# A change to a kernel

A Trainium2 kernel in raw Bass. Each change is traced through the code before it is run; then its result is given, and at the end why.

## The inputs

From the reference program:

~~~python
kernel_name = 'mk_gnn_resnorm_d4_gnn_r32_96f92c'
~~~

The reference program's inputs, by name, type and shape:

~~~text
x: float32 [50000, 128]
src: int32 [25000]
dst: int32 [25000]
edge_attr_128: float32 [25000, 128]
L0_gnn_W: float32 [128, 128]
L0_gnn_b: float32 [128]
L0_gnn_gamma: float32 [128]
L0_gnn_beta: float32 [128]
L1_gnn_weight: float32 [128, 128]
L1_gnn_bias: float32 [128]
L2_gnn_Wq: float32 [128, 128]
L2_gnn_bq: float32 [128]
L2_gnn_Wk: float32 [128, 128]
L2_gnn_bk: float32 [128]
L2_gnn_Wv: float32 [128, 128]
L2_gnn_bv: float32 [128]
L2_gnn_Wo: float32 [128, 128]
L2_gnn_bo: float32 [128]
L2_gnn_Wc: float32 [128, 8]
L2_gnn_bc: float32 [8]
L2_gnn_W1: float32 [128, 512]
L2_gnn_b1: float32 [512]
L2_gnn_W2: float32 [512, 128]
L2_gnn_b2: float32 [128]
L2_gnn_g1: float32 [128]
L2_gnn_be1: float32 [128]
L2_gnn_g2: float32 [128]
L2_gnn_be2: float32 [128]
L3_gnn_W: float32 [128, 128]
L3_gnn_b: float32 [128]
L3_gnn_alpha: float32 []
L3_gnn_gamma: float32 [128]
L3_gnn_beta: float32 [128]
~~~

## The kernel

This version passes the check below. Parts that the changes do not touch are left out, as marked.

~~~python
from contextlib import ExitStack
import concourse.bass as bass
from concourse import mybir
F32 = mybir.dt.float32
BF16 = mybir.dt.bfloat16
I32 = mybir.dt.int32
ALU = mybir.AluOpType
ACT = mybir.ActivationFunctionType
AX = mybir.AxisListType
P = 128
D = 128
N = 50000
E = 25000
NH = 8
HD = D // NH
T = 200
EP = T * P
TB = 100
GT = 4
EG = T // GT
NJ = 8
NG = N // (P * NJ)
TAILP = (N - NG * P * NJ) // NJ
NCOL = (NG + 1) * NJ
# ... lines 25 to 28 left out
def after(n, k=1):
# ... lines 30 to 35 left out
    def sb(self, stack, name, shape, dt=F32):
        return stack.enter_context(self.nc.sbuf_tensor(name, shape, dt))
    def ps(self, stack, name, shape, dt=F32):
        return stack.enter_context(self.nc.psum_tensor(name, shape, dt))
# ... lines 40 to 50 left out
        rows = k.sb(st, "ids_rows_i", [TB, 2, 2, P], I32)
# ... lines 52 to 62 left out
        stored = k.sem(st, "ids_stored")
# ... lines 64 to 158 left out
        table = [k.ps(st, f"cnt_table{a}", [P, 512]) for a in range(2)]
# ... lines 160 to 216 left out
def paced(eng, k, sem, value):
    eng.wait_ge(sem, value)
    eng.sem_inc(k.paces, 1)
def rank_phase(k):
    nc = k.nc
    with ExitStack() as st:
        row_b = k.sb(st, "rank_row_b", [P, 2, 2, GT * P])
# ... lines 224 to 234 left out
        rank = k.sb(st, "rank_rank", [P, 2 * GT], I32)
        load_s = k.sb(st, "rank_payload_slot", [P, 2 * GT, 4], I32)
        table = k.ps(st, "rank_table", [P, 512])
        look = [k.ps(st, f"rank_look{b}", [P, 2, 512]) for b in range(2)]
# ... lines 239 to 246 stand in the diff
            @block.sync
            def _(sp):
                with sp.Fori(0, EG // 2) as i:
                    for u in range(2):
                        g = i * 2 + u
                        sp.wait_ge(s["row_free"], after(g))
# ... lines 253 to 257 left out
            def _(pool):
                nc.gpsimd.iota(eid[:, :], pattern=[[P, T]], base=0, channel_multiplier=1).then_inc(s["numbered"], 1)
                with pool.Fori(0, EG // 2) as i:
                    for u in range(2):
                        paced(pool, k, s["ranked"], after(i * 2 + u, GT))
                        for j in range(GT):
                            q = u * GT + j
                            nc.gpsimd.indirect_dma_start(
# ... lines 266 to 272 stand in the diff
                dve.wait_ge(s["numbered"], 1)
                nc.vector.memset(load4[:, :, 3], 0)
                nc.vector.tensor_copy(load4[:, :, 2], eid[:, :])
                for a in range(2):
                    nc.vector.tensor_copy(load4[:, :, a], k.id_col[:, 0, a, :]).then_inc(s["filled"], 1)
                dve.wait_ge(s["filled"], 2)
                dve.sem_inc(s["row_free"], 2)
# ... lines 280 to 301 left out
                        dve.sem_inc(s["row_free"], 1)
# ... lines 303 to 365 left out
        same = k.sb(st, tag + "_same", [P, T])
# ... lines 367 to 440 left out
def segment_sum_phase(k, order, table, width, index, dest, tag, weigh, project=None, bias=None):
    nc = k.nc
    with ExitStack() as st:
        rows = k.sb(st, tag + "_rows", [P, 2, GT, width])
        index_s = k.sb(st, tag + "_index", [P, 2, GT], I32)
        last_s = k.sb(st, tag + "_last", [P, 2, GT], I32)
        row_b = k.sb(st, tag + "_row_b", [P, 2, GT, P])
        same = k.sb(st, tag + "_same", [P, 2, GT, P])
        cross = k.sb(st, tag + "_cross", [P, 2, GT, P])
        vals = k.sb(st, tag + "_vals", [P, 2, GT, D]) if weigh else rows
        sums = k.sb(st, tag + "_sums", [P, 2, GT, D])
        acc = [k.ps(st, f"{tag}_acc{j}", [P, 512]) for j in range(GT)]
        if project is not None:
            turned_sb = k.sb(st, tag + "_turned_sb", [P, 2, GT, P])
            sent = k.sb(st, tag + "_sent", [P, 2, GT, D])
            pt = [k.ps(st, f"{tag}_pt{u}", [P, GT, P]) for u in range(2)]
            pp = [k.ps(st, f"{tag}_pp{u}", [P, GT, D]) for u in range(2)]
        else:
            sent = sums
        names = ["index", "rows_free", "row_ready0", "row_ready1", "row_free", "masks", "masks_free",
# ... lines 461 to 469 stand in the diff
            @block.sync
            def _(sp):
                with sp.Fori(0, EG // 2) as i:
                    for u in range(2):
                        g = i * 2 + u
                        sp.wait_ge(s["row_free"], after(g))
# ... lines 476 to 479 left out
            def _(pool):
                pool.sem_inc(s["sent_free"], 2)
                with pool.Fori(0, EG // 2) as i:
                    for u in range(2):
# ... lines 484 to 490 left out
                        for j in range(GT):
                            nc.gpsimd.indirect_dma_start(
                                out=rows[:, u, j, :], out_offset=None, in_=table,
                                in_offset=bass.IndirectOffsetOnAxis(ap=index_s[:, u, j:j + 1], axis=0))\
                                .then_inc(s[f"got{u}"], 16)
                    for u in range(2):
                        paced(pool, k, s["project_copied" if project is not None else "copied"],
                              after(i * 2 + u) if project is not None else after(i * 2 + u, GT) + 1)
                        for j in range(GT):
                            nc.gpsimd.indirect_dma_start(
                                out=dest, out_offset=bass.IndirectOffsetOnAxis(ap=last_s[:, u, j:j + 1], axis=0),
# ... lines 502 to 508 stand in the diff
                nc.vector.memset(sums[:, 1, GT - 1, :], 0.0).then_inc(s["start"], 1)
                dve.wait_ge(s["start"], 1)
                dve.sem_inc(s["row_free"], 2)
                if weigh:
                    dve.sem_inc(s["rows_free"], 2)
                with dve.Fori(0, EG // 2) as i:
                    for u in range(2):
# ... lines 516 to 518 left out
                        cols = [c[:, bass.ds(g * GT, GT)].unsqueeze(2).broadcast_to([P, GT, P])
                                for c in (order.id_col, order.prev_col)]
                        nc.vector.tensor_tensor(same[:, u, :, :], row_b[:, u, :, :], cols[0], ALU.is_equal)
                        nc.vector.tensor_tensor(cross[:, u, :, :], row_b[:, u, :, :], cols[1],
# ... lines 523 to 529 stand in the diff
                            dve.sem_inc(s["rows_free"], 1)
            @block.scalar
            def _(act):
                act.sem_inc(s["copied"], 1)
                with act.Fori(0, EG // 2) as i:
                    for u in range(2):
                        g = i * 2 + u
                        for j in range(GT):
                            if j == 0:
                                act.wait_ge(s["sent_free"], after(g))
# ... lines 540 to 550 left out
            def _(pe):
# ... lines 552 to 555 left out
                with pe.Fori(0, EG // 2) as i:
                    for u in range(2):
                        g = i * 2 + u
                        pe.wait_ge(s["masks"], after(g))
# ... lines 560 to 566 stand in the diff
                            before = sums[:, u, j - 1, :] if j else sums[:, 1 - u, GT - 1, :]
                            pe.wait_ge(s["copied"], g * GT + j + 1)
                            mm = nc.tensor.matmul(acc[j][:, 0:D], cross[:, u, j, :], before, start=False, stop=True)
                            mm.then_inc(s["summed"], 1)
                        pe.wait_ge(s["summed"], after(g, GT))
# ... lines 572 to 574 left out
                        if project is not None:
                            pe.wait_ge(s["copied"], after(g, GT) + 1)
# ... lines 577 to 588 left out
        stored = k.sem(st, "zero_stored")
# ... lines 590 to 601 left out
    def __init__(self, id_row, id_col, prev_col, last_idx, payload=None, eid=None, cap_own=None, cap_far=None,
                 last_cap=None):
        self.id_row, self.id_col, self.prev_col, self.last_idx = id_row, id_col, prev_col, last_idx
        self.payload, self.eid, self.cap_own, self.cap_far, self.last_cap = payload, eid, cap_own, cap_far, last_cap
class Chain:
    def __init__(self, eng, sem, steps):
        self.eng, self.sem, self.steps = eng, sem, steps
    def begin(self, n):
        self.n, self.count = n, 0
    def link(self, ins):
        self.count += 1
        ins.then_inc(self.sem, 1)
# ... lines 614 to 627 stand in the diff
        for m in (most, most + 1):
# ... lines 629 to 635 stand in the diff
    return table[at, :].rearrange("(p j) d -> p j d", p=p)
class Linear:
    def __init__(self, k, st, tag, weight, bias=None, cols=NJ, out=None, spare=None):
        self.k, self.weight, self.bias, self.cols = k, weight, bias, cols
# ... lines 640 to 644 left out
        self.copied = k.sem(st, tag + "_copied")
        self.made = k.sem(st, tag + "_made")
        self.free = k.sem(st, tag + "_free")
# ... lines 648 to 674 left out
    def __init__(self, k, st, tag, cols=NJ, eps=EPS, factor=1.0, slots=2):
# ... lines 676 to 737 left out
        self.free = k.sem(st, tag + "_free")
# ... lines 739 to 743 left out
    def load(self, sp, n, i, u, p):
        sp.wait_ge(self.free, n + 1)
        sp.dma_start(self.x[0:p, u, :, :], node_rows(self.k.x, n, p)).then_inc(self.ready[u], 16)
        sp.dma_start(self.agg[0:p, u, :, :], node_rows(self.k.agg, n, p)).then_inc(self.ready[u], 16)
# ... lines 748 to 775 left out
        acc = k.ps(st, "mom_acc", [P, 512])
# ... lines 777 to 842 left out
                pe.sem_inc(s["summed"], 1)
# ... lines 844 to 857 left out
        got = k.sem(st, "const_got")
# ... lines 859 to 912 left out
                def store(what, c, rows):
                    def stage(n, i, u, p):
                        sp.wait_ge(s["normed" if c == 0 else "scaled"], n + 1)
                        sp.dma_start(node_rows(k.layer1, n, p, 2 * D)[:, :, c * D:(c + 1) * D], rows[0:p, u, :, :])\
                          .then_inc(s[f"{what}_stored{u}"], 16)
                    return stage
# ... lines 919 to 932 left out
                dve.sem_inc(s["reduced"], 1)
# ... lines 934 to 948 left out
                def reduce(n, i, u, p):
                    dve.wait_ge(s["squared"], n + 1)
                    nc.vector.tensor_reduce(length[0:p, u, 0, :],
                                            square[0:p, :, :].rearrange("p j (h d) -> p (j h) d", h=NH), AX.X,
                                            ALU.add).then_inc(s["reduced"], 1)
# ... lines 954 to 1015 left out
        ends = k.sb(st, "rs_ends", [P, 2, T])
# ... lines 1017 to 1068 left out
def exchange_phase(k, tag):
    nc = k.nc
    with ExitStack() as st:
        part = k.sb(st, tag + "_part", [TB, 2, 2, D])
        total = k.sb(st, tag + "_total", [TB, 2, 2, D])
        ps = [k.ps(st, f"{tag}_ps{a}", [P, 2, D]) for a in range(2)]
        s = {x: k.sem(st, f"{tag}_{x}") for x in ("got", "made", "out", "put")}
        with nc.Block() as block:
# ... lines 1077 to 1093 left out
            def _(pe):
                pe.wait_ge(s["got"], 64)
                for a in range(2):
                    for out in range(2):
                        for b in range(2):
                            last = nc.tensor.matmul(ps[a][0:TB, out, :], k.handed[:, a, b, out * TB:(out + 1) * TB],
# ... lines 1100 to 1349 stand in the diff
CE = CT * P
Q = NH * CH
# ... lines 1352 to 1359 left out
        ps = k.ps(st, "aw_ps", [P, 512])
# ... lines 1361 to 1385 left out
def scores_phase(k, o):
    nc = k.nc
    C = 2 * GT
    with ExitStack() as st:
        rows = k.sb(st, "sc_rows", [P, 2, C, 2 * D])
        index_s = k.sb(st, "sc_index", [P, 2, 2, GT], I32)
# ... lines 1392 to 1398 left out
        terms = k.sb(st, "sc_terms", [P, GT, D])
        dots = k.sb(st, "sc_dots", [P, GT, NH])
# ... lines 1401 to 1404 left out
        names = ["index", "free", "attr0", "attr1", "attr_tail", "attr_free", "added", "normed", "turned", "copied",
# ... lines 1406 to 1413 stand in the diff
            @block.sync
            def _(sp):
                edge_attr = k.a["edge_attr_128"]
                def put(g, i, u):
# ... lines 1418 to 1445 left out
            def _(pool):
                with pool.Fori(0, EG // 2) as i:
                    for u in range(2):
# ... lines 1449 to 1453 left out
                        for c in range(2):
                            for j in range(GT):
                                nc.gpsimd.indirect_dma_start(
                                    out=rows[:, u, c * GT + j, :], out_offset=None, in_=k.layer1,
                                    in_offset=bass.IndirectOffsetOnAxis(ap=index_s[:, u, c, j:j + 1], axis=0))\
                                    .then_inc(k.gathered[u], 16)
            @block.vector
            def _(dve):
                norm.prepare(dve)
                nc.vector.memset(attr[:, :, :, :], 0.0).then_inc(s["cleared"], 1)
                dve.wait_ge(s["cleared"], 1)
# ... lines 1465 to 1471 stand in the diff
                    dve.sem_inc(s["free"], 1)
# ... lines 1473 to 1475 left out
                def score(g, i, u):
                    dve.wait_ge(s["query"], g + 1)
                    nc.vector.tensor_tensor(terms[:, :, :], query[:, :, :], out_ps[1][:, :, :],
                                            ALU.mult).then_inc(s["product"], 1)
                    dve.wait_ge(s["product"], g + 1)
# ... lines 1481 to 1498 left out
                def values(g, i, u):
                    act.wait_ge(s["made"], g + 2)
                    act.wait_ge(s["scored"], g + 1)
                    nc.scalar.activation(query[:, :, :], out_ps[0][:, :, :], ACT.Copy).then_inc(s["query"], 1)
                    act.wait_ge(s["value_free"], g + 1)
                    nc.scalar.activation(value[:, u, :, :], out_ps[2][:, :, :], ACT.Copy).then_inc(s["value"], 1)
                act.sem_inc(s["copied"], 1)
# ... lines 1506 to 1553 left out
        def sb(name, shape, dt=F32):
            return k.sb(st, "sm_" + name, shape, dt)
# ... lines 1556 to 1560 left out
        score = sb("score", [Q, CE])
        p = sb("p", [Q, CE])
        run = sb("run", [Q, 2, CE])
# ... lines 1564 to 1569 left out
        end_ps = k.ps(st, "sm_end_ps", [P, 512])
# ... lines 1571 to 1602 left out
                    v.tensor_copy(score[:, kt * P:(kt + 1) * P], t_ps[0:Q, kt % 4, :]).then_inc(s["copied"], 1)
# ... lines 1604 to 1698 left out
                    nc.tensor.transpose(end_ps[0:1, 0:Q], col[:, 0:1], k.ident[0:Q, 0:Q]).then_inc(s["ends"], 1)
# ... lines 1700 to 1711 left out
        rows = k.sb(st, "fill_rows", [P, NJ, D])
        load_constants(k, [(rows[:, j, :], row.partition_broadcast(P)) for j in range(NJ)])
        stored = k.sem(st, "fill_stored")
# ... lines 1715 to 1727 left out
        def sb(name, shape):
            return k.sb(st, "tf_" + name, shape)
# ... lines 1730 to 1732 left out
        both = sb("both", [P, 2, NJ, 2 * D])
# ... lines 1734 to 1756 left out
                def load(n, i, u, p):
                    sp.wait_ge(s["free"], n + 1)
                    sp.dma_start(both[0:p, u, :, :], node_rows(k.layer1, n, p, 2 * D)).then_inc(s[f"ready{u}"], 16)
# ... lines 1760 to 1762 left out
                def store(n, i, u, p):
                    sp.wait_ge(s["x3_made"], n + 3)
                    sp.dma_start(node_rows(k.x3, n, p), x3[0:p, u, :, :]).then_inc(s[f"stored{u}"], 16)
# ... lines 1766 to 1777 left out
                def freed(n, i, u, p):
                    pool.wait_ge(s["added"], n + 1)
                    pool.sem_inc(s["free"], 1)
# ... lines 1781 to 1789 left out
                pool.sem_inc(s["free"], 2)
# ... lines 1791 to 1892 left out
def mean_layer_phase(k, out):
    nc = k.nc
    a = k.a
    with ExitStack() as st:
        def sb(name, shape):
            return k.sb(st, "ml_" + name, shape)
# ... lines 1899 to 1937 left out
                def load(n, i, u, p):
                    sp.wait_ge(s["free"], n + 1)
                    sp.wait_ge(s["shifted"], n + 1)
                    sp.dma_start(x3[0:p, u, :, :], node_rows(k.x3, n, p)).then_inc(s[f"ready{u}"], 16)
                    sp.dma_start(agg[0:p, u, :, :], node_rows(k.agg, n, p)).then_inc(s[f"ready{u}"], 16)
                def store(n, i, u, p):
                    sp.wait_ge(s["res_made"], n + 3)
                    sp.dma_start(node_rows(out, n, p), res[0:p, u, :, :]).then_inc(s[f"stored{u}"], 16)
# ... lines 1946 to 1973 left out
                dve.sem_inc(s["free"], 2)
# ... lines 1975 to 1989 left out
                    dve.sem_inc(s["free"], 1)
# ... lines 1991 to 2021 left out
        clear_semaphores(nc, [x for norm in norms for x in norm.sems] + conv.sems + list(s.values()))
ROUTING_STEPS = 4
def build(nc, a, out):
    k = Ctx(nc, None)
    k.a = a
# ... lines 2027 to 2033 stand in the diff
        k.dst_row = nc.dram_tensor("dst_row", (EP + 1,), F32, kind="Internal").ap()
        k.low_row = nc.dram_tensor("low_row", (EP,), F32, kind="Internal").ap()
        k.sorted4 = nc.dram_tensor("sorted4", (EP, 4), I32, kind="Internal").ap()
# ... lines 2037 to 2040 left out
        k.pairs = nc.dram_tensor("pairs", (EP, 2 * D), F32, kind="Internal").ap()
        k.end_sums = nc.dram_tensor("end_sums", (2, T, D), F32, kind="Internal").ap()
        k.handed_sums = nc.dram_tensor("handed_sums", (2, T, D), F32, kind="Internal").ap()
        k.values = nc.dram_tensor("values", (EP, D + NH), F32, kind="Internal").ap()
# ... lines 2045 to 2047 left out
        k.qkv_b = k.sb(st, "qkv_b", [1, 3, D])
        k.wc = k.sb(st, "wc", [P, NH])
# ... lines 2050 to 2056 stand in the diff
        k.ones3 = k.sb(st, "ones3", [3, P], BF16)
        k.zeros = k.sb(st, "zeros", [P, NJ * D])
# ... lines 2059 to 2063 left out
        k.before = k.sb(st, "before", [P, P])
        k.earlier = k.sb(st, "earlier", [P, P])
        k.last_part = k.sb(st, "last_part", [P, 1])
        k.id_col = k.sb(st, "id_col", [P, 1, 2, T])
# ... lines 2068 to 2093 left out
        with ExitStack() as routing:
            k.vals = k.sb(routing, "vals", [P, T, D])
            k.end_mask = k.sb(routing, "end_mask", [P, T, 2])
            k.ends2 = k.sb(routing, "ends2", [2, T])
            k.handed = k.sb(routing, "handed", [TB, 2, 2, T])
            routing_setup_phase(k, by_src)
            for step in range(ROUTING_STEPS + 1):
# ... lines 2101 to 2106 stand in the diff
        fill_phase(k, k.msum, a["L2_gnn_bo"])
        def by_head(dve, out, rows, g):
            return nc.vector.tensor_tensor(
                out.rearrange("p t (h d) -> p t h d", h=NH), rows[:, :, 0:D].rearrange("p t (h d) -> p t h d", h=NH),
                rows[:, :, D:D + NH].unsqueeze(3).broadcast_to([P, GT, NH, HD]), ALU.mult)
# ... lines 2112 to 2134 left out
~~~

## The check

Each version is built for the chip and then run in the instruction-level simulator with its race detector on. The run must end, and the outputs must be finite and agree with the reference within bounds. A version can fail by a data race, a semaphore race, a deadlock, NaN or inf, wrong values, a read of memory that it has not written, or a refusal by the build. The simulator fills memory that was never written with NaN and refuses most reads of bytes that still belong to an earlier tile.

## Change 1, to the kernel above

~~~diff
--- before.py
+++ after.py
@@ -239,8 +239,8 @@
         names = ["numbered", "filled", "row_ready0", "row_ready1", "row_free", "hot", "marked", "copied", "added",
                  "looked", "look_free", "ids", "twins", "picks", "ranked", "slot_free0", "slot_free1"]
         s = {x: k.sem(st, "rank_" + x) for x in names}
-        out0 = k.scatter_count
-        k.scatter_count += (EG // 2) * 16 * GT
+        out0 = list(k.scatter_base)
+        k.scatter_base = [x + (EG // 2) * 16 * GT for x in k.scatter_base]
         sems = list(s.values())
         s.update(sent0=k.scattered[0], sent1=k.scattered[1])
         with nc.Block() as block:
@@ -266,7 +266,7 @@
                                 out=k.sorted4[:, :], out_offset=bass.IndirectOffsetOnAxis(ap=rank[:, q:q + 1], axis=0),
                                 in_=load_s[:, q, :], in_offset=None).then_inc(s[f"sent{u}"], 16)
                     for u in range(2):
-                        pool.wait_ge(s[f"sent{u}"], i * (16 * GT) + (out0 + 16 * GT))
+                        pool.wait_ge(s[f"sent{u}"], i * (16 * GT) + (out0[u] + 16 * GT))
                         pool.sem_inc(s[f"slot_free{u}"], 1)
             @block.vector
             def _(dve):
@@ -461,9 +461,9 @@
                  "weighed", "summed", "copied", "sent_free", "start", "turned", "turned_copied",
                  "projected", "project_copied", "picked"]
         s = {x: k.sem(st, f"{tag}_{x}") for x in names}
-        in0, out0 = k.gather_count, k.scatter_count
-        k.gather_count += (EG // 2) * 16 * GT
-        k.scatter_count += (EG // 2) * 16 * GT
+        in0, out0 = list(k.gather_base), list(k.scatter_base)
+        k.gather_base = [x + (EG // 2) * 16 * GT for x in k.gather_base]
+        k.scatter_base = [x + (EG // 2) * 16 * GT for x in k.scatter_base]
         sems = list(s.values())
         s.update(got0=k.gathered[0], got1=k.gathered[1], put0=k.scattered[0], put1=k.scattered[1])
         with nc.Block() as block:
@@ -502,7 +502,7 @@
                                 in_=sent[:, u, j, :], in_offset=None, bounds_check=N - 1, oob_is_err=False)\
                                 .then_inc(s[f"put{u}"], 16)
                     for u in range(2):
-                        pool.wait_ge(s[f"put{u}"], i * (16 * GT) + (out0 + 16 * GT))
+                        pool.wait_ge(s[f"put{u}"], i * (16 * GT) + (out0[u] + 16 * GT))
                         pool.sem_inc(s["sent_free"], 1)
             @block.vector
             def _(dve):
@@ -523,7 +523,7 @@
                                                 ALU.is_equal).then_inc(s["masks"], 1)
                         dve.wait_ge(s["masks"], after(g))
                         dve.sem_inc(s["row_free"], 1)
-                        dve.wait_ge(s[f"got{u}"], i * (16 * GT) + (in0 + 16 * GT))
+                        dve.wait_ge(s[f"got{u}"], i * (16 * GT) + (in0[u] + 16 * GT))
                         if weigh:
                             weigh(dve, vals[:, u, :, :], rows[:, u, :, :], g).then_inc(s["weighed"], 1)
                             dve.wait_ge(s["weighed"], after(g))
@@ -560,7 +560,7 @@
                         if weigh:
                             pe.wait_ge(s["weighed"], after(g))
                         else:
-                            pe.wait_ge(s[f"got{u}"], i * (16 * GT) + (in0 + 16 * GT))
+                            pe.wait_ge(s[f"got{u}"], i * (16 * GT) + (in0[u] + 16 * GT))
                         for j in range(GT):
                             nc.tensor.matmul(acc[j][:, 0:D], same[:, u, j, :], vals[:, u, j, :], start=True,
                                              stop=False)
@@ -614,14 +614,14 @@
         self.eng.wait_ge(self.sem, self.n * self.steps + self.count)
     def end(self):
         assert self.count == self.steps
-def staggered(eng, *stages):
+def staggered(eng, *stages, full=NG, tail=TAILP):
     most = max(lag for _, lag in stages)
     def static(m):
         for stage, lag in stages:
             n = m - lag
-            if 0 <= n <= NG:
-                stage(n, n // 2, n % 2, TAILP if n == NG else P)
-    pairs = (NG - most) // 2
+            if 0 <= n < full or (n == full and tail):
+                stage(n, n // 2, n % 2, tail if n == full else P)
+    pairs = (full - most) // 2
     for m in range(most):
         static(m)
     with eng.Fori(0, pairs) as i:
@@ -629,7 +629,7 @@
             for stage, lag in stages:
                 n = m - lag
                 stage(i * 2 + n, i + n // 2, n % 2, P)
-    for m in range(most + 2 * pairs, NG + 1 + most):
+    for m in range(most + 2 * pairs, full + 1 + most):
         static(m)
 def node_rows(table, n, p, width=D):
     at = slice(n * P * NJ, n * P * NJ + p * NJ) if isinstance(n, int) else bass.ds(n * (P * NJ), P * NJ)
@@ -1100,250 +1100,262 @@
                                                     part[:, 1 - a, b, :], start=(b == 0), stop=(b == 1))
                 last.then_inc(s["made"], 1)
         clear_semaphores(nc, list(s.values()))
+RT = 2 * GT
+RU = T // RT
 def routing_phase(k, o, step, last_step, tag):
     nc = k.nc
     first, last = step == 0, step == last_step
-    F = GT * D
+    F = RT * D
     with ExitStack() as st:
         def sb(name, shape, dt=F32):
             return k.sb(st, f"{tag}_{name}", shape, dt)
-        if not last:
-            pair = sb("pair", [P, 2, GT, 2, D])
         if first:
-            own = sb("own", [P, 2, GT, D])
-            index_s = sb("index", [P, 2, 2, GT], I32)
+            pair = sb("pair", [P, 2, RT, 2, D])
+            own = sb("own", [P, 2, RT, D])
+            index_s = sb("index", [P, 2, 2, RT], I32)
         else:
-            row_b = sb("row_b", [P, 2, GT, P])
-            same = sb("same", [P, 2, GT, P])
-            ends = sb("ends", [2, 2, GT, P])
-            handed = sb("handed", [2, 2, GT, D])
-            y_sb = sb("y", [P, 2, GT, D])
-            acc = [k.ps(st, f"{tag}_acc{u}", [P, GT, D]) for u in range(2)]
+            same = sb("same", [P, 2, RT, P])
+            ends = sb("ends", [2, 2, RT, P])
+            handed = sb("handed", [2, 2, RT, D])
+            y_sb = sb("y", [P, 2, RT, D])
+            acc = [k.ps(st, f"{tag}_acc{u}", [P, RT, D]) for u in range(2)]
         if last:
-            sent = sb("sent", [P, 2, GT, D])
-            last_s = sb("last", [P, 2, GT], I32)
+            sent = sb("sent", [P, 2, RT, D])
+            last_s = sb("last", [P, 2, RT], I32)
         else:
-            mask_s = sb("mask", [P, 2, GT, 2])
-            end_out = sb("end_out", [2, 2, GT, D])
-            end_ps = [k.ps(st, f"{tag}_end{u}", [P, GT, D]) for u in range(2)]
-            weight = sb("weight", [P, 2, GT * NH])
-        terms = sb("terms", [P, 2, 2, GT, D])
-        dots = sb("dots", [P, 2, 2, GT * NH])
-        logs = sb("logs", [P, 2, GT * NH])
-        inv = sb("inv", [P, 2, GT * NH])
-        score = sb("score", [P, 2, GT * NH])
-        names = ["index", "free", "rows0", "rows1", "row_free", "same", "ends",
-                 "summed", "acc_free", "copied", "squared", "product", "reduced", "log", "inverse", "scored",
-                 "weighed", "valued", "paired", "masked", "end_made", "end_copied", "end_put0", "end_put1", "end_free",
-                 "sent", "sent_free", "paired_put0", "paired_put1"]
+            if not first:
+                far = sb("far", [P, 2, RT, D])
+                both = sb("both", [P, 2, RT, D])
+            mask_s = sb("mask", [P, 2, RT, 2])
+            end_out = sb("end_out", [2, RT, D])
+            end_ps = [k.ps(st, f"{tag}_end{u}", [P, RT, D]) for u in range(2)]
+            weight = sb("weight", [P, 2, RT * NH])
+        terms = sb("terms", [P, 2, RT, D])
+        dots = sb("dots", [P, 2, 2, RT * NH])
+        logs = sb("logs", [P, 2, RT * NH])
+        inv = sb("inv", [P, 2, RT * NH])
+        score = sb("score", [P, 2, RT * NH])
+        names = ["index", "free", "rows0", "rows1", "far0", "far1", "both0", "both1", "row_free", "same", "ends",
+                 "summed", "copied", "squared", "product", "reduced", "log", "inverse", "scored", "masked",
+                 "weighed", "valued", "paired", "end_made", "end_copied", "end_put", "sent", "sent_free",
+                 "paired_put0", "paired_put1"]
         s = {x: k.sem(st, f"{tag}_{x}") for x in names}
-        in0, out0 = k.gather_count, k.scatter_count
-        k.gather_count += (EG // 2) * 32 * GT * first
-        k.scatter_count += (EG // 2) * 16 * GT * last
+        even, odd = (RU + 1) // 2, RU // 2
+        in0, out0 = list(k.gather_base), list(k.scatter_base)
+        for u, units in enumerate((even, odd)):
+            k.gather_base[u] += units * 32 * RT * first
+            k.scatter_base[u] += units * 16 * RT * last
         sems = list(s.values())
         s.update(own0=k.gathered[0], own1=k.gathered[1], put0=k.scattered[0], put1=k.scattered[1])
-        def tiles(column, g):
-            return column[:, bass.ds(g * GT, GT)]
-        def edge_rows(table, g, width):
-            return table[bass.ds(g * F, F), :].rearrange("(t p) c -> p t c", p=P)
+        def tiles(column, n):
+            return column[:, n * RT:n * RT + RT] if isinstance(n, int) else column[:, bass.ds(n * RT, RT)]
+        def rows_at(n, width):
+            return slice(n * width, n * width + width) if isinstance(n, int) else bass.ds(n * width, width)
+        def edge_rows(table, n):
+            return table[rows_at(n, F), :].rearrange("(t p) c -> p t c", p=P)
         def by_head(ap):
             return ap.rearrange("p t (h d) -> p t h d", h=NH)
         def per_head(ap):
-            return ap.rearrange("p (t h) -> p t h", h=NH).unsqueeze(3).broadcast_to([P, GT, NH, HD])
+            return ap.rearrange("p (t h) -> p t h", h=NH).unsqueeze(3).broadcast_to([P, RT, NH, HD])
+        def run(eng, *stages):
+            staggered(eng, *stages, full=RU, tail=None)
         with nc.Block() as block:
             @block.sync
             def _(sp):
-                def load(g, i, u):
-                    sp.wait_ge(s["row_free"], g + 1)
-                    sp.dma_start(row_b[:, u, :, :].rearrange("p t e -> p (t e)"),
-                                 o.id_row[bass.ds(g * F, F)].partition_broadcast(P)).then_inc(s[f"rows{u}"], 16)
-                    sp.dma_start(handed[:, u, :, :], k.handed_sums[:, bass.ds(g * GT, GT), :])\
+                def load_rows(n, i, u, p):
+                    sp.wait_ge(s["row_free"], n + 1)
+                    sp.dma_start(same[:, u, :, :].rearrange("p t e -> p (t e)"),
+                                 o.id_row[rows_at(n, F)].partition_broadcast(P)).then_inc(s[f"rows{u}"], 16)
+                    sp.dma_start(handed[:, u, :, :], k.handed_sums[:, rows_at(n, RT), :])\
                       .then_inc(s[f"rows{u}"], 16)
-                    if not last:
-                        sp.dma_start(pair[:, u, :, :, :].rearrange("p t c d -> p t (c d)"),
-                                     edge_rows(k.pairs, g, 2 * D)).then_inc(s[f"rows{u}"], 16)
-                def store(g, i, u):
-                    if first:
-                        sp.wait_ge(s["paired"], g + 1)
-                        sp.dma_start(edge_rows(k.pairs, g, 2 * D), pair[:, u, :, :, :]
-                                     .rearrange("p t c d -> p t (c d)")).then_inc(s[f"paired_put{u}"], 16)
-                    sp.wait_ge(s["end_copied"], g + 1)
-                    sp.dma_start(k.end_sums[:, bass.ds(g * GT, GT), :], end_out[:, u, :, :])\
-                      .then_inc(s[f"end_put{u}"], 16)
-                def stored(g, i, u):
-                    sp.wait_ge(s[f"end_put{u}"], i * 16 + 16)
-                    if first:
-                        sp.wait_ge(s[f"paired_put{u}"], i * 16 + 16)
-                    sp.sem_inc(s["end_free"], 1)
-                sp.sem_inc(s["end_free"], 2)
-                with sp.Fori(0, EG // 2) as i:
-                    for stage in ([] if first else [load]) + ([] if last else [store, stored]):
-                        for u in range(2):
-                            stage(i * 2 + u, i, u)
+                def load_far(n, i, u, p):
+                    sp.wait_ge(s["reduced"], n + 1)
+                    sp.dma_start(far[:, u, :, :], edge_rows(k.pairs, n)[:, :, 0:D]).then_inc(s[f"far{u}"], 16)
+                def load_both(n, i, u, p):
+                    sp.wait_ge(s["valued"], n + 1)
+                    sp.dma_start(both[:, u, :, :], edge_rows(k.pairs, n)[:, :, D:2 * D]).then_inc(s[f"both{u}"], 16)
+                def store_pair(n, i, u, p):
+                    sp.wait_ge(s["paired"], n + 1)
+                    sp.dma_start(edge_rows(k.pairs, n), pair[:, u, :, :, :].rearrange("p t c d -> p t (c d)"))\
+                      .then_inc(s[f"paired_put{u}"], 16)
+                def store_ends(n, i, u, p):
+                    sp.wait_ge(s["end_copied"], n + 1)
+                    sp.dma_start(k.end_sums[:, rows_at(n, RT), :], end_out[:, :, :]).then_inc(s["end_put"], 16)
+                if first:
+                    sp.sem_inc(s["end_put"], 16)
+                    run(sp, (store_pair, 1), (store_ends, 2))
+                    sp.wait_ge(s["paired_put0"], 16 * even)
+                    sp.wait_ge(s["paired_put1"], 16 * odd)
+                    sp.wait_ge(s["end_put"], 16 * RU + 16)
+                elif last:
+                    run(sp, (load_rows, 0))
+                else:
+                    sp.sem_inc(s["end_put"], 16)
+                    run(sp, (load_rows, 0), (load_far, 0), (load_both, 0), (store_ends, 3))
+                    sp.wait_ge(s["end_put"], 16 * RU + 16)
             @block.gpsimd
             def _(pool):
-                def gather(g, i, u):
-                    pool.wait_ge(s["free"], g + 1)
-                    pool.sem_inc(k.paces, 1)
-                    paced(pool, k, s["end_free"], g + 1)
-                    nc.gpsimd.tensor_copy(index_s[:, u, 0, :], tiles(o.cap_far, g))
-                    nc.gpsimd.tensor_copy(index_s[:, u, 1, :], tiles(o.cap_own, g)).then_inc(s["index"], 1)
-                    paced(pool, k, s["index"], g + 1)
-                    for j in range(GT):
+                def gather(n, i, u, p):
+                    paced(pool, k, s["free"], n + 1)
+                    nc.gpsimd.tensor_copy(index_s[:, u, 0, :], tiles(o.cap_far, n))
+                    nc.gpsimd.tensor_copy(index_s[:, u, 1, :], tiles(o.cap_own, n)).then_inc(s["index"], 1)
+                    paced(pool, k, s["index"], n + 1)
+                    for j in range(RT):
                         for c, out in ((0, pair[:, u, j, 0, :]), (1, own[:, u, j, :])):
                             nc.gpsimd.indirect_dma_start(
                                 out=out, out_offset=None, in_=k.layer1_halves,
                                 in_offset=bass.IndirectOffsetOnAxis(ap=index_s[:, u, c, j:j + 1], axis=0))\
                                 .then_inc(s[f"own{u}"], 16)
-                def values(g, i, u):
-                    paced(pool, k, s["weighed"], g + 1)
-                    nc.gpsimd.tensor_tensor(
-                        by_head(k.vals[:, bass.ds(g * GT, GT), :]), by_head(pair[:, u, :, 1, :]),
-                        per_head(weight[:, u, :]), ALU.mult)\
-                        .then_inc(s["valued"], 1)
-                    paced(pool, k, s["end_made"], g + 1)
-                    nc.gpsimd.tensor_copy(mask_s[:, u, :, :], tiles(k.end_mask, g)).then_inc(s["masked"], 1)
-                    paced(pool, k, s["valued"], g + 1)
-                    if not first:
-                        pool.sem_inc(s["row_free"], 1)
-                def scatter(g, i, u):
-                    paced(pool, k, s["sent"], g + 1)
-                    nc.gpsimd.tensor_copy(last_s[:, u, :], tiles(o.last_cap, g)).then_inc(s["index"], 1)
-                    paced(pool, k, s["index"], g + 1)
-                    for j in range(GT):
+                def values(n, i, u, p):
+                    paced(pool, k, s["weighed"], n + 1)
+                    paced(pool, k, s[f"both{u}"], i * 16 + 16)
+                    nc.gpsimd.tensor_tensor(by_head(tiles(k.vals, n)), by_head(both[:, u, :, :]),
+                                            per_head(weight[:, u, :]), ALU.mult).then_inc(s["valued"], 1)
+                    paced(pool, k, s["end_made"], n + 1)
+                    nc.gpsimd.tensor_copy(mask_s[:, u, :, :], tiles(k.end_mask, n)).then_inc(s["masked"], 1)
+                def scatter(n, i, u, p):
+                    paced(pool, k, s["sent"], n + 3)
+                    nc.gpsimd.tensor_copy(last_s[:, u, :], tiles(o.last_cap, n)).then_inc(s["index"], 1)
+                    paced(pool, k, s["index"], n + 1)
+                    for j in range(RT):
                         nc.gpsimd.indirect_dma_start(
                             out=k.layer1_halves,
                             out_offset=bass.IndirectOffsetOnAxis(ap=last_s[:, u, j:j + 1], axis=0),
                             in_=sent[:, u, j, :], in_offset=None, bounds_check=2 * N - 1, oob_is_err=False)\
                             .then_inc(s[f"put{u}"], 16)
-                def scattered(g, i, u):
-                    pool.wait_ge(s[f"put{u}"], i * (16 * GT) + (out0 + 16 * GT))
+                def scattered(n, i, u, p):
+                    pool.wait_ge(s[f"put{u}"], i * (16 * RT) + (out0[u] + 16 * RT))
                     pool.sem_inc(s["sent_free"], 1)
-                if not first and not last:
-                    pool.sem_inc(s["row_free"], 2)
-                if last:
+                if first:
+                    run(pool, (gather, 0))
+                elif last:
                     pool.sem_inc(s["sent_free"], 2)
-                with pool.Fori(0, EG // 2) as i:
-                    for stage in ([gather] if first else []) + ([scatter, scattered] if last else [values]):
-                        for u in range(2):
-                            stage(i * 2 + u, i, u)
+                    run(pool, (scatter, 0), (scattered, 1))
+                else:
+                    pool.sem_inc(s["valued"], 2)
+                    run(pool, (values, 0))
             @block.vector
             def _(dve):
-                rows = 32 if last else 48
-                def equal(g, i, u):
-                    dve.wait_ge(s[f"rows{u}"], i * rows + rows)
-                    dve.wait_ge(s["summed"], g + 1)
-                    nc.vector.tensor_tensor(same[:, u, :, :], row_b[:, u, :, :],
-                                            tiles(o.id_col, g).unsqueeze(2).broadcast_to([P, GT, P]),
+                def equal(n, i, u, p):
+                    dve.wait_ge(s[f"rows{u}"], i * 32 + 32)
+                    nc.vector.tensor_tensor(ends[:, u, :, :], same[0:2, u, :, :],
+                                            tiles(k.ends2, n).unsqueeze(2).broadcast_to([2, RT, P]),
+                                            ALU.is_equal).then_inc(s["ends"], 1)
+                    dve.wait_ge(s["ends"], n + 1)
+                    nc.vector.tensor_tensor(same[:, u, :, :], same[:, u, :, :],
+                                            tiles(o.id_col, n).unsqueeze(2).broadcast_to([P, RT, P]),
                                             ALU.is_equal).then_inc(s["same"], 1)
-                    nc.vector.tensor_tensor(ends[:, u, :, :], row_b[0:2, u, :, :],
-                                            tiles(k.ends2, g).unsqueeze(2).broadcast_to([2, GT, P]),
-                                            ALU.is_equal).then_inc(s["ends"], 1)
-                def pairs(g, i, u):
-                    dve.wait_ge(s[f"own{u}"], i * (32 * GT) + (in0 + 32 * GT))
+                def pairs(n, i, u, p):
+                    dve.wait_ge(s[f"own{u}"], i * (32 * RT) + (in0[u] + 32 * RT))
                     nc.vector.tensor_tensor(pair[:, u, :, 1, :], pair[:, u, :, 0, :], own[:, u, :, :],
                                             ALU.add).then_inc(s["paired"], 1)
-                def reduce(g, i, u):
+                def reduce(n, i, u, p):
                     if not last:
                         if not first:
-                            dve.wait_ge(s["copied"], g + 1)
-                        left = own[:, u, :, :] if first else y_sb[:, u, :, :]
-                        nc.vector.tensor_tensor(terms[:, u, 0, :, :], left, pair[:, u, :, 0, :],
+                            dve.wait_ge(s["copied"], n + 3)
+                            dve.wait_ge(s["reduced"], n + 2)
+                            dve.wait_ge(s[f"far{u}"], i * 16 + 16)
+                        nc.vector.tensor_tensor(terms[:, 0, :, :], own[:, u, :, :] if first else y_sb[:, u, :, :],
+                                                pair[:, u, :, 0, :] if first else far[:, u, :, :],
                                                 ALU.mult).then_inc(s["product"], 1)
-                        dve.wait_ge(s["product"], g + 1)
+                        dve.wait_ge(s["product"], n + 1)
                     lo, hi = (0, 1) if first else (1, 2) if last else (0, 2)
                     if not first:
-                        dve.wait_ge(s["squared"], g + 1)
+                        dve.wait_ge(s["squared"], n + 1)
                     nc.vector.tensor_reduce(dots[:, u, lo:hi, :],
-                                            terms[:, u, lo:hi, :, :].rearrange("p c t (h d) -> p (c t h) d", h=NH),
+                                            terms[:, lo:hi, :, :].rearrange("p c t (h d) -> p (c t h) d", h=NH),
                                             AX.X, ALU.add).then_inc(s["reduced"], 1)
-                def scored(g, i, u):
-                    if first:
-                        return
-                    dve.wait_ge(s["inverse"], g + 1)
+                def scored(n, i, u, p):
+                    dve.wait_ge(s["inverse"], n + 1)
                     if last:
-                        dve.wait_ge(s["sent_free"], g + 1)
+                        dve.wait_ge(s["sent_free"], n + 1)
                         nc.vector.tensor_tensor(by_head(sent[:, u, :, :]), by_head(y_sb[:, u, :, :]),
-                                                per_head(inv[:, u, :]),
-                                                ALU.mult).then_inc(s["sent"], 1)
-                        dve.wait_ge(s["sent"], g + 1)
-                        dve.sem_inc(s["row_free"], 1)
+                                                per_head(inv[:, u, :]), ALU.mult).then_inc(s["sent"], 1)
                     else:
                         nc.vector.tensor_tensor(score[:, u, :], dots[:, u, 0, :], inv[:, u, :],
                                                 ALU.mult).then_inc(s["scored"], 1)
-                def freed(g, i, u):
-                    if first:
-                        dve.wait_ge(s["valued"], g + 1)
-                        dve.sem_inc(s["free"], 1)
-                if last:
-                    dve.sem_inc(s["row_free"], 2)
+                def first_values(n, i, u, p):
+                    dve.wait_ge(s["end_made"], n + 1)
+                    nc.vector.tensor_copy(mask_s[:, u, :, :], tiles(k.end_mask, n)).then_inc(s["masked"], 1)
+                    dve.wait_ge(s["weighed"], n + 1)
+                    nc.vector.tensor_tensor(by_head(tiles(k.vals, n)), by_head(pair[:, u, :, 1, :]),
+                                            per_head(weight[:, u, :]), ALU.mult).then_inc(s["valued"], 1)
+                    dve.wait_ge(s["valued"], n + 3)
+                    dve.wait_ge(s[f"paired_put{u}"], i * 16 + 16)
+                    dve.sem_inc(s["free"], 1)
                 if first:
                     dve.sem_inc(s["free"], 2)
-                with dve.Fori(0, EG // 2) as i:
-                    for stage in ([pairs] if first else [equal]) + [reduce, scored, freed]:
-                        for u in range(2):
-                            stage(i * 2 + u, i, u)
+                    dve.sem_inc(s["valued"], 2)
+                    run(dve, (pairs, 0), (reduce, 0), (first_values, 0))
+                else:
+                    dve.sem_inc(s["reduced"], 2)
+                    if last:
+                        dve.sem_inc(s["sent"], 2)
+                    run(dve, (scored, 2), (equal, 0), (reduce, 1))
             @block.scalar
             def _(act):
-                def squares(g, i, u):
-                    if first:
-                        return
-                    act.wait_ge(s["summed"], g + 3)
+                def squares(n, i, u, p):
+                    act.wait_ge(s["summed"], n + 1)
+                    if last:
+                        act.wait_ge(s["sent"], n + 1)
                     nc.scalar.activation(y_sb[:, u, :, :], acc[u][:, :, :], ACT.Copy).then_inc(s["copied"], 1)
-                    act.wait_ge(s["copied"], g + 1)
-                    nc.scalar.activation(terms[:, u, 1, :, :], y_sb[:, u, :, :], ACT.Square).then_inc(s["squared"], 1)
-                def inverse(g, i, u):
-                    if first:
-                        return
-                    act.wait_ge(s["reduced"], g + 1)
+                    act.wait_ge(s["copied"], n + 3)
+                    act.wait_ge(s["reduced"], n + 2)
+                    nc.scalar.activation(terms[:, 1, :, :], y_sb[:, u, :, :], ACT.Square).then_inc(s["squared"], 1)
+                def inverse(n, i, u, p):
+                    act.wait_ge(s["reduced"], n + 3)
                     nc.scalar.activation(logs[:, u, :], dots[:, u, 1, :], ACT.Ln).then_inc(s["log"], 1)
-                    act.wait_ge(s["log"], g + 1)
+                    act.wait_ge(s["log"], n + 1)
                     nc.scalar.activation(inv[:, u, :], logs[:, u, :], ACT.Exp, scale=-0.5).then_inc(s["inverse"], 1)
-                def weigh(g, i, u):
-                    if last:
-                        return
-                    act.wait_ge(s["reduced" if first else "scored"], g + 1)
+                def weigh(n, i, u, p):
+                    act.wait_ge(s["reduced" if first else "scored"], n + 1)
                     nc.scalar.activation(weight[:, u, :], dots[:, u, 0, :] if first else score[:, u, :],
                                          ACT.Exp).then_inc(s["weighed"], 1)
-                def copy_ends(g, i, u):
-                    if last:
-                        return
-                    act.wait_ge(s["end_made"], g + 3)
-                    act.wait_ge(s["end_free"], g + 1)
-                    nc.scalar.activation(end_out[:, u, :, :], end_ps[u][0:2, :, :], ACT.Copy)\
+                def copy_ends(n, i, u, p):
+                    act.wait_ge(s["end_made"], n + 3)
+                    act.wait_ge(s["end_put"], n * 16 + 16)
+                    nc.scalar.activation(end_out[:, :, :], end_ps[u][0:2, :, :], ACT.Copy)\
                         .then_inc(s["end_copied"], 1)
-                with act.Fori(0, EG // 2) as i:
-                    for stage in (squares, inverse, weigh, copy_ends):
-                        for u in range(2):
-                            stage(i * 2 + u, i, u)
+                if not first:
+                    act.sem_inc(s["copied"], 2)
+                if first:
+                    run(act, (weigh, 0), (copy_ends, 1))
+                elif last:
+                    run(act, (squares, 0), (inverse, 0))
+                else:
+                    run(act, (squares, 1), (weigh, 2), (copy_ends, 3), (inverse, 1))
             @block.tensor
             def _(pe):
-                def sums(g, i, u):
-                    if first:
-                        return
-                    pe.wait_ge(s["same"], g + 1)
-                    pe.wait_ge(s["ends"], g + 1)
-                    for j in range(GT):
-                        nc.tensor.matmul(acc[u][:, j, :], same[:, u, j, :], k.vals[:, bass.ds(g * GT + j, 1), :],
+                def sums(n, i, u, p):
+                    pe.wait_ge(s["same"], n + 1)
+                    pe.wait_ge(s["copied"], n + 1)
+                    for j in range(RT):
+                        nc.tensor.matmul(acc[u][:, j, :], same[:, u, j, :], k.vals[:, rows_at_tile(n, j), :],
                                          start=True, stop=False)
                         mm = nc.tensor.matmul(acc[u][:, j, :], ends[:, u, j, :], handed[:, u, j, :], start=False,
                                               stop=True)
                     mm.then_inc(s["summed"], 1)
-                def end_sums(g, i, u):
-                    if last:
-                        return
-                    pe.wait_ge(s["valued"], g + 1)
-                    paced(pe, k, s["masked"], g + 1)
-                    for j in range(GT):
-                        mm = nc.tensor.matmul(end_ps[u][0:2, j, :], mask_s[:, u, j, :],
-                                              k.vals[:, bass.ds(g * GT + j, 1), :], start=True, stop=True)
+                    pe.wait_ge(s["summed"], n + 1)
+                    pe.sem_inc(s["row_free"], 1)
+                def end_sums(n, i, u, p):
+                    pe.wait_ge(s["valued"], n + 3)
+                    paced(pe, k, s["masked"], n + 1)
+                    for j in range(RT):
+                        mm = nc.tensor.matmul(end_ps[u][0:2, j, :], mask_s[:, u, j, :], k.vals[:, rows_at_tile(n, j), :],
+                                              start=True, stop=True)
                     mm.then_inc(s["end_made"], 1)
-                pe.sem_inc(s["summed"], 2)
-                pe.sem_inc(s["end_made"], 2)
-                with pe.Fori(0, EG // 2) as i:
-                    for stage in (sums, end_sums):
-                        for u in range(2):
-                            stage(i * 2 + u, i, u)
+                def rows_at_tile(n, j):
+                    return slice(n * RT + j, n * RT + j + 1) if isinstance(n, int) else bass.ds(n * RT + j, 1)
+                if not last:
+                    pe.sem_inc(s["end_made"], 2)
+                if not first:
+                    pe.sem_inc(s["row_free"], 2)
+                if first:
+                    run(pe, (end_sums, 0))
+                elif last:
+                    run(pe, (sums, 0))
+                else:
+                    run(pe, (sums, 0), (end_sums, 3))
         clear_semaphores(nc, sems)
 CH = 8
 CT = T // CH
@@ -1406,8 +1418,8 @@
                  "made", "query", "value", "value_put0", "value_put1", "value_free", "product", "dots", "scored",
                  "emptied", "cleared"]
         s = {x: k.sem(st, "sc_" + x) for x in names}
-        in0 = k.gather_count
-        k.gather_count += (EG // 2) * 32 * GT
+        in0 = list(k.gather_base)
+        k.gather_base = [x + (EG // 2) * 32 * GT for x in k.gather_base]
         full = E // (GT * P)
         assert full % 2 == 0 and full + 2 == EG
         with nc.Block() as block:
@@ -1465,7 +1477,7 @@
                 dve.sem_inc(s["free"], 2)
                 dve.sem_inc(s["scored"], 1)
                 def add(g, i, u):
-                    dve.wait_ge(k.gathered[u], i * (32 * GT) + (in0 + 32 * GT))
+                    dve.wait_ge(k.gathered[u], i * (32 * GT) + (in0[u] + 32 * GT))
                     nc.vector.tensor_tensor(xin[:, u, :, :], rows[:, u, :, 0:D], rows[:, u, :, D:2 * D],
                                             ALU.add).then_inc(s["added"], 1)
                     dve.wait_ge(s["added"], g + 1)
@@ -2027,7 +2039,7 @@
     k.x, k.src, k.dst = a["x"], a["src"], a["dst"]
     with ExitStack() as st:
         k.paces = k.sem(st, "paces")
-        k.gather_count = k.scatter_count = 0
+        k.gather_base, k.scatter_base = [0, 0], [0, 0]
         k.gathered = [k.sem(st, f"gathered{u}") for u in range(2)]
         k.scattered = [k.sem(st, f"scattered{u}") for u in range(2)]
         k.src_row = nc.dram_tensor("src_row", (EP + 1,), F32, kind="Internal").ap()
@@ -2050,7 +2062,6 @@
         k.bc = k.sb(st, "bc", [1, NH])
         k.wo = k.sb(st, "wo", [P, D])
         k.bo_row = k.sb(st, "bo_row", [1, D])
-        k.scores = k.sb(st, "scores", [P, T, NH])
         k.gcn_w = k.sb(st, "gcn_w", [P, D])
         k.gcn_c = k.sb(st, "gcn_c", [P, D])
         k.ones = k.sb(st, "ones", [P, P])
@@ -2101,6 +2112,7 @@
                 if step:
                     exchange_phase(k, f"ex{step}")
                 routing_phase(k, by_src, step, ROUTING_STEPS, f"ro{step}")
+        k.scores = k.sb(st, "scores", [P, T, NH])
         attention_weights_phase(k)
         scores_phase(k, by_dst)
         softmax_phase(k, by_dst)
~~~

### Trace

1. Hunks in order.
   - Rank, segment-sum and scores phases: scalar `gather_count`/`scatter_count` become per-slot lists `gather_base`/`scatter_base`. The waits on `sent`, `put`, `got` and `gathered` take `out0[u]` or `in0[u]`.
   - `staggered` gains `full` and `tail`.
   - `routing_phase`: units of `RT = 8` tiles, `RU = 25` units. `row_b` goes (ids land in `same`), and `pair` is kept only in the first step. `far`, `both` and semaphores `far*`, `both*` and `end_put` are new; `end_out` and `terms` become single-buffered. PSUM `acc` and `end_ps` are doubled.
   - `build`: counters initialised as lists; `k.scores` allocated after the `routing` stack.

2. Bases. In the untouched-size phases both slots advance by `25*16*4`, as the scalar did. In routing, slot 0 gets 13 units and slot 1 gets 12. One unit of gathers is 8*2 DMAs, 256 counts, so the bases rise by 3328 and 3072. The wait `i * (32 * RT) + (in0[u] + 32 * RT)` gives 256 above `in0[u]` for i=0, and 3328 above it for unit 24 (i=12, u=0). For scatters a unit is 128, giving 1664 and 1536. The later phases read the differing bases by u. Consistent.

3. `staggered` with `full=25, tail=None`.
   - Lag 0 only: 12 pairs cover 0..23, then static m=24; m=25 meets `n == full and tail`, false.
   - Most=2: static 0,1; 11 pairs cover m=2..23; static 24..27.
   - Most=3: static 0..2; pairs cover 3..24; static 25..28. Lag 3 ends at n=24 at m=27, and lag 0 inside the loop ends at n=24.
   Slot n%2 and `i + n // 2` match static n//2. The defaults keep `NG` and `TAILP` for old callers. Every unit runs once.

4. PSUM. `acc[u]` is 8*128*4 = 4096 bytes, two banks; two of them plus two `end_ps` take eight banks. Segment-sum with a projection already takes eight, so nothing persistent holds a bank. Tile j lies wholly in one bank (j 0..3, then 4..7). Does `start=True` for j+1 harm j? The Trainium skill's PSUM page says it clears written bits over the bank, not data, and j's two matmuls are finished in issue order by then. The copies read 1024 elements across two banks; the advanced-details page allows several banks in one read.

5. SBUF, middle step: `same`, `ends`, `handed`, `y`, `far`, `both` and `terms` at 8192 each is 57344; `end_out` 4096, `mask` 128, `weight` 512, `dots` 1024, three at 512. That is 64640 bytes. With `vals` 102400, `end_mask` 1600, `ends2` 800 and `handed` 3200 the sum is 172640, out of about 212992. About 40 KB stay for persistent tensors, whose full list is left out. The old step held about 42560, so net growth is about 15.7 KB after `k.scores` (6400) moves out. No total can be formed; a remaining risk.

6. First step, buffers.
   - `gather` n waits `free >= n+1` with preset 2, so `first_values` n-2 has ended. That stage waited `valued >= n+3` and `paired_put{u}`, so `pair` and `own` have no reader left.
   - Is `terms[:, 0]`, now single, safe? `reduce` n comes after `first_values` n-1, which waited `weighed >= n`, and `weigh` n-1 waited `reduced >= n`.
   - `weight[u]`: `weigh` n follows `reduced` n+1, issued after `first_values` n-2 waited for `valued`.
   - `mask_s[u]`: `end_made >= n+1` with preset 2 means `end_sums` n-2 ended.
   - `end_ps[u]`: `end_sums` n needs `valued` n, thus `weigh` n. ScalarE issues `copy_ends` n-2 at m=n-1, before `weigh` n. The skill calls ScalarE's queue strict FIFO, so the read precedes.

7. First step, progress. `first_values` m waits for `store_pair` m, which SP issues at m+1 after `store_ends` m-2. That needs `copy_ends` m-2, on ScalarE at m-1, and so `end_sums` m-2, whose values are older. None needs unit m's free. At the end `paired_put0` reaches 208, `paired_put1` 192 and `end_put` 16+400 = 416, the three values awaited.

8. `end_put`: SP adds 16, then DMAs add 16 each. `copy_ends` n waits `n * 16 + 16`: n=0 passes on the preset, n=1 needs store 0, n=24 needs 400. Could a partial count from another store satisfy it? Store n is issued only after `end_copied >= n+1`, after that wait, so one store is in flight. The DMA page advises a dedicated semaphore that is 0 at first DMA use. Here the preset is 16, but the preset is ordered before the first DMA through `copy_ends` 0, so no count is ambiguous. Whether the checker enforces the advice is not shown.

9. Middle step, loads and masks. `load_rows` waits `row_free >= n+1` (preset 2; PE adds one after `summed`), so `sums` n-2 is done with `same`, `ends` and `handed`. Two loads give 32, awaited in full. `equal` first reads `same[0:2]` into `ends`, waits for it, then overwrites `same` in place. Does the in-place form corrupt? Source and destination elements coincide, and `tensor_tensor` has no 2-port mode. PE waits for `same`, which follows `ends`.

10. Middle step, arithmetic buffers.
   - `far[u]`: load n waits `reduced >= n+1`, so `reduce` n-2 ended. `both[u]`: `valued >= n+1`, so `values` n-2 ended.
   - `y_sb[u]`: the Copy of n has no direct wait on its reader. ScalarE ran `inverse` n-1 at m=n, which waited `reduced >= n+2`: `reduce` n-1 ended, and so n-2.
   - `terms`: Square n waits `reduced >= n+2`; `reduce` n waits the same before writing half 0.
   - `weight[u]`: `copy_ends` n-2 at m=n+1 waited for `end_sums` n-2, which waited for `values` n-2; `weigh` n follows at m=n+2.
   - `dots`, `inv` and `score` are separated by `scored` n-1 waiting for `inverse` n-1, and by FIFO issue.
   - `vals`: `values` n follows `weigh`, `scored`, `inverse`, `reduce`, `squares` and finally `sums` n.

11. Middle step, cycle at m=10. `load_rows` 10 needs `sums` 8. VectorE: `scored` 8 needs `inverse` 8 (ScalarE m=9), then `equal` 10, then `reduce` 9. ScalarE: `squares` 9, `weigh` 8, `copy_ends` 7, `inverse` 9. PE: `sums` 10, then `end_sums` 7. `copy_ends` 7 waits for PE, which waits for `equal` 10, which waits for `load_rows` 10, before SP's `load_both` 10. `load_both` 10 needs `values` 8, from `weigh` 8, with no need of `copy_ends` 7. `reduce` 9 needs `squares` 9, issued first on ScalarE. `store_ends` 7 is last. The graph has no cycle.

12. Last step. `squares` n waits `sent >= n+1` (preset 2), so `scored` n-2 has read `y_sb[u]`. `scatter` n waits `sent >= n+3`; `scored` n waits `sent_free >= n+1`, supplied by `scattered` n-2 at Pool m=n-1. Only `terms` half 1 and `dots` half 1 are touched, and both are written. `inverse` n needs `reduce` n, which needs `equal` n+1, whose `row_free` is `sums` n-1. It proceeds.

13. Weighing. No race, cycle or miscount was found. The riskiest new access is the Copy into `y_sb[u]` without its own wait, closed by `act.wait_ge(s["reduced"], n + 3)` in the preceding `inverse`. Unclosed are the SBUF total and any left-out use of `k.scores` before its new place. The forecast is a pass.

Verdict before the run: it passes the check (chance of passing: 77 in 100).

### Result

The version passed the check.

## Why change 1 passed

A near version deadlocked:

~~~text
DeadlockException: Deadlock detected!
simulate(): machine quiescent with 11 timeline(s) still parked — deadlock:
  Core 0: ACT waits for SP, SP waits for PL, PL waits for ACT.
  The program has branches, so an instruction said to be still to come may never run.
  Core 0: ACT is stuck at I-4158 (Activation, kernel.py:1317): ro1_end_put (Sem127) is 16 and must be >= 32. SP I-3845 (DMACopy, kernel.py:1183) would add 16, but comes 4 instructions after I-12688, where SP is stuck; 6 more instructions would add to it.
[cut]
~~~

From that version to this one:

~~~diff
--- before.py
+++ after.py
@@ -1192,5 +1192,5 @@
                 else:
                     sp.sem_inc(s["end_put"], 16)
-                    run(sp, (load_rows, 0), (load_far, 0), (load_both, 0), (store_ends, 5))
+                    run(sp, (load_rows, 0), (load_far, 0), (load_both, 0), (store_ends, 3))
                     sp.wait_ge(s["end_put"], 16 * RU + 16)
             @block.gpsimd
~~~

The place most easily broken is the loop of waits between SP, ScalarE and Pool in the middle routing step. By the code, `copy_ends` n+1 waits for `end_put` from store n, since `end_out` is single. With `(store_ends, 3)` SP issues store n at m=n+3, behind `load_both` n+3. That load waits `valued >= n+4`; with the preset of 2 this means `values` n+1, fed by `weigh` n+1. ScalarE runs that at m=n+3, before `copy_ends` n+1 at m=n+4, so the wait can be met.

The near version had `(store_ends, 5)`. Store 0 then stood at m=5, behind `load_both` 5, which needs `values` 3 and so `weigh` 3, on ScalarE at m=5. ScalarE was stopped earlier, at `copy_ends` 1 (m=4). The message agrees: `ro1_end_put (Sem127) is 16 and must be >= 32`, with ACT waiting for SP, SP for PL, PL for ACT. The message gives SP's stuck instruction only as I-12688; of SP's waits in this step only the one in `load_both`, on `valued`, is for Pool.

The deciding rule comes from the code: each engine meets its waits in program order, so a store must not stand behind a load that needs ScalarE work placed after the wait for that store. By the same count a lag of 4 would also hold; not run.

On a chip. No chip run of this version is shown, and a pass in the simulator leaves that open.

The trace in hindsight. The forecast was right. One figure is false: step 2 has the slots of every untouched-size phase advance by 25*16*4, but `scores_phase` adds `(EG // 2) * 32 * GT`, which is 25*32*4, to its gathers as it did before; that the bases are consistent still holds. Step 11 decided it by tracing the engines at m=10, but it is incomplete: it follows `copy_ends` 7 to PE and omits its wait `act.wait_ge(s["end_put"], n * 16 + 16)`, which needs store 6. Recounted, store 6 stands at SP m=9 behind `load_both` 9, which needs `weigh` 7, on ScalarE at m=9, so it closes. Step 8 checks the values of `end_put` and that one store is in flight, but not the trip in which SP reaches the store. Step 13 names `y_sb[u]` as riskiest; its closing wait is sound, but the near version broke elsewhere. The pass settles the doubts on SBUF space (step 5), the preset before a DMA semaphore (step 8) and the left-out uses of `k.scores` (step 13), for the checker.

To carry over. When a change gives pipeline stages different lags on several engines and makes a buffer single, take every wait for that buffer's release, find the trip in which the releasing engine reaches it, and check that no earlier wait in that trip needs work the waiting engine has placed later.
